# A change to a kernel

A Trainium2 kernel in Tile for eight cores. Each change is traced through the code before it is run; then its result is given, and at the end why.

## The inputs

The reference program's inputs, by name, type and shape, before any split over the cores:

~~~text
x: bfloat16 [64, 32, 256]
ctx_512: bfloat16 [64, 257, 128]
L0_xattn_Wq: bfloat16 [256, 1024]
L0_xattn_Wk: bfloat16 [128, 1024]
L0_xattn_Wv: bfloat16 [128, 1024]
L0_xattn_Wo: bfloat16 [1024, 256]
L0_xattn_bo: bfloat16 [256]
L0_attn_Wq: bfloat16 [256, 256]
L0_attn_bq: bfloat16 [256]
L0_attn_Wk: bfloat16 [256, 256]
L0_attn_bk: bfloat16 [256]
L0_attn_Wv: bfloat16 [256, 256]
L0_attn_bv: bfloat16 [256]
L0_attn_Wo: bfloat16 [256, 256]
L0_attn_bo: bfloat16 [256]
L0_attn_nrope_freq: bfloat16 [1]
L0_ffn_Wr: bfloat16 [8, 256]
L0_ffn_br: bfloat16 [8]
L0_ffn_Wl1: bfloat16 [8, 256, 1024]
L0_ffn_bl1: bfloat16 [8, 1024]
L0_ffn_Wl2: bfloat16 [8, 512, 256]
L0_ffn_bl2: bfloat16 [8, 256]
L0_ffn_biases_N: bfloat16 [8]
~~~

## The kernel

This version passes the check below.

~~~python
import math
import concourse.bass as bass
from concourse import mybir
F32 = mybir.dt.float32
BF16 = mybir.dt.bfloat16
U32 = mybir.dt.uint32
I32 = mybir.dt.int32
AF = mybir.ActivationFunctionType
OP = mybir.AluOpType
AX = mybir.AxisListType
NB = 8
NQ = 32
NK = 257
KT = [(0, 86), (86, 86), (172, 85)]
H = 16
NE = 8
def input_shard_spec():
    s8 = ("core_a", "core_b", "hbm")
    return {"x": (s8, None, None), "ctx_512": (s8, None, None)}
def kernel(tc, ins, outs):
    nc = tc.nc
    x_d, ctx_d = ins["x"], ins["ctx_512"]
    out_d = outs[0]
    P = 128
    import contextlib
    with contextlib.ExitStack() as es:
        wp = es.enter_context(tc.tile_pool(name="wp", bufs=1))
        wk = es.enter_context(tc.tile_pool(name="wk", bufs=2))
        ps = es.enter_context(tc.tile_pool(name="ps", bufs=1, space=bass.MemoryType.PSUM))
        def psS(shape, dt=F32, name="psS"):
            return ps.tile(shape, dt, tag="S", bufs=3, name=name)
        def psT(shape, dt=F32, name="psT"):
            return ps.tile(shape, dt, tag="T", bufs=2, name=name)
        def psO(shape, dt=F32, name="psO"):
            return ps.tile(shape, dt, tag="O", bufs=1, name=name)
        def psM(shape, dt=F32, name="psM", c=0):
            return ps.tile(shape, dt, tag=f"M{c}", bufs=1, name=name)
        frq = wp.tile([P, 1], BF16, name="frq")
        x_sb = wp.tile([P, 2, 256], BF16, name="x_sb")
        wk_sb = wp.tile([P, 1024], BF16, name="wk_sb")
        wq_sb = wp.tile([P, 2, 1024], BF16, name="wq_sb")
        ctx_sb = wp.tile([P, NB, 3, 128], BF16, name="ctx_sb")
        wv_sb = wp.tile([P, 1024], BF16, name="wv_sb")
        wo_sb = wp.tile([P, 8, 256], BF16, name="wo_sb")
        w2_sb = wp.tile([P, 2, 768], BF16, name="w2_sb")
        wo2_sb = wp.tile([P, 2, 256], BF16, name="wo2_sb")
        def load_ctx(eng, kt, hf):
            k0, kn = KT[kt]
            eng.dma_start(out=ctx_sb[:kn, 4 * hf:4 * hf + 4, kt, :], in_=ctx_d[4 * hf:4 * hf + 4, k0:k0 + kn, :].rearrange("b p c -> p b c"))
        brow = wp.tile([1, 256 + 768 + 256], BF16, name="brow")
        rrow = wp.tile([1, 2, 2 * NE], BF16, name="rrow")
        nc.vector.memset(rrow[:], 0.0)
        wr_sb = wp.tile([NE, 256], BF16, name="wr_sb")
        bl1_sb = wp.tile([64, 128], BF16, name="bl1_sb")
        bl2_sb = wp.tile([NE, 256], BF16, name="bl2_sb")
        nc.sync.dma_start(out=x_sb[:], in_=x_d[:, :, :].rearrange("b q d -> (b q) d").rearrange("(h p) d -> p h d", p=P))
        nc.scalar.dma_start(out=frq[:], in_=ins["L0_attn_nrope_freq"][:].unsqueeze(0).to_broadcast([P, 1]))
        nc.sync.dma_start(out=wq_sb[:], in_=ins["L0_xattn_Wq"].rearrange("(k p) n -> p k n", p=P))
        nc.scalar.dma_start(out=wk_sb[:], in_=ins["L0_xattn_Wk"][:, :])
        for kt in range(3):
            load_ctx(nc.sync, kt, 0)
        for kt in range(3):
            load_ctx(nc.sync, kt, 1)
        nc.sync.dma_start(out=wv_sb[:], in_=ins["L0_xattn_Wv"][:, :])
        nc.sync.dma_start(out=wo_sb[:], in_=ins["L0_xattn_Wo"].rearrange("(k p) n -> p k n", p=P))
        nc.sync.dma_start(out=brow[:, 0:256], in_=ins["L0_xattn_bo"][:].unsqueeze(0))
        for i, n in enumerate(["Wq", "Wk", "Wv"]):
            nc.sync.dma_start(out=w2_sb[:, :, i * 256:(i + 1) * 256], in_=ins["L0_attn_" + n].rearrange("(k p) n -> p k n", p=P))
        for off, n in [(256, "L0_attn_bq"), (512, "L0_attn_bk"), (768, "L0_attn_bv"), (1024, "L0_attn_bo")]:
            nc.sync.dma_start(out=brow[:, off:off + 256], in_=ins[n][:].unsqueeze(0))
        nc.sync.dma_start(out=wo2_sb[:], in_=ins["L0_attn_Wo"].rearrange("(k p) n -> p k n", p=P))
        nc.sync.dma_start(out=wr_sb[:], in_=ins["L0_ffn_Wr"][:, :])
        nc.sync.dma_start(out=bl1_sb[:], in_=ins["L0_ffn_bl1"].rearrange("e (k p) -> (e k) p", p=P))
        nc.sync.dma_start(out=rrow[:, 1, NE:2 * NE], in_=ins["L0_ffn_biases_N"][:].unsqueeze(0))
        for a in range(2):
            nc.sync.dma_start(out=rrow[:, 0, a * NE:(a + 1) * NE], in_=ins["L0_ffn_br"][:].unsqueeze(0))
        nc.sync.dma_start(out=bl2_sb[:], in_=ins["L0_ffn_bl2"][:, :])
        wl1_sb, wl2_sb = [], []
        for e in range(NE):
            a = wp.tile([P, 2, 1024], BF16, name=f"wl1_{e}")
            nc.sync.dma_start(out=a[:], in_=ins["L0_ffn_Wl1"][e].rearrange("(k p) n -> p k n", p=P))
            wl1_sb.append(a)
            b = wp.tile([P, 4, 256], BF16, name=f"wl2_{e}")
            nc.sync.dma_start(out=b[:], in_=ins["L0_ffn_Wl2"][e].rearrange("(k p) n -> p k n", p=P))
            wl2_sb.append(b)
        nc.scalar.preload_act_table_set("silu_and_others")
        def make_ident(t, n):
            nc.gpsimd.memset(t, 0.0)
            nc.gpsimd.affine_select(out=t, in_=t, compare_op=OP.not_equal, fill=1.0, base=0, pattern=[[-1, n]], channel_multiplier=1)
        warm = wp.tile([P, 512], BF16, name="warm")
        nc.vector.memset(warm[:], 0.0)
        idb = wp.tile([P, P], BF16, name="idb")
        make_ident(idb[:], P)
        mhalf = wp.tile([P, 2], F32, name="mhalf")
        nc.gpsimd.memset(mhalf[:], -0.5)
        iota_p = wp.tile([P, 1], I32, name="iota_p")
        nc.gpsimd.iota(iota_p[:], pattern=[[0, 1]], base=0, channel_multiplier=1)
        io8i = wp.tile([P, 16], I32, name="io8i")
        nc.gpsimd.iota(io8i[:], pattern=[[1, 16]], base=0, channel_multiplier=0)
        ones_r = wp.tile([1, P], BF16, name="ones_r")
        nc.gpsimd.memset(ones_r[:], 1.0)
        idf = wp.tile([P, P], F32, name="idf")
        make_ident(idf[:], P)
        Pts = []
        for i in range(3):
            t = wp.tile([P, 4, NK + 1], BF16, name=f"Pt{i}")
            nc.gpsimd.memset(t[:, :, NK:NK + 1], 0.0)
            Pts.append(t)
        def layernorm(src, out_ap, tagp):
            st = wk.tile([P, 6], F32, tag=tagp + "st", name="st")
            nc.vector.bn_stats(out=st[:], in_=src)
            mv = wk.tile([P, 2], F32, tag=tagp + "mv", name="mv")
            nc.vector.bn_aggr(out=mv[:], in_=st[:])
            ve = wk.tile([P, 1], F32, tag=tagp + "ve", name="ve")
            nc.vector.tensor_scalar(out=ve[:], in0=mv[:, 1:2], scalar1=1e-5, scalar2=None, op0=OP.add)
            rs = wk.tile([P, 1], F32, tag=tagp + "rs", name="rs")
            nc.gpsimd.tensor_tensor(out=rs[:], in0=ve[:], in1=mhalf[:, 0:1], op=OP.pow)
            yield
            nc.vector.tensor_scalar(out=out_ap, in0=src, scalar1=mv[:, 0:1], scalar2=rs[:, 0:1], op0=OP.subtract, op1=OP.mult)
        def mm(out, lhsT, rhs, start=True, stop=True):
            nc.tensor.matmul(out, lhsT, rhs, start=start, stop=stop)
        ENG = mybir.EngineType
        xn1T = wp.tile([P, 2, 2, P], BF16, name="xn1T")
        wkT = wp.tile([P, 8, P], BF16, name="wkT")
        ctxT = wp.tile([P, NB, NK + 1], BF16, name="ctxT")
        qT = wp.tile([P, 2, 8, P], BF16, name="qT")
        QT = wp.tile([P, NB, H, NQ], BF16, name="QT")
        mv1 = wp.tile([P, 2, 2], F32, name="mv1")
        ve1 = wp.tile([P, 2], F32, name="ve1")
        rs1 = wp.tile([P, 2], F32, name="rs1")
        pos_i = wp.tile([P, 1], I32, name="pos_i")
        posf = wp.tile([P, 1], F32, name="posf")
        io16 = wp.tile([P, 16], F32, name="io16")
        nexp = wp.tile([P, 16], F32, name="nexp")
        base_t = wp.tile([P, 1], F32, name="base_t")
        base_b = wp.tile([P, 16], F32, name="base_b")
        ang = wp.tile([P, 16], F32, name="ang")
        acs = wp.tile([P, 16], F32, name="acs")
        sn = wp.tile([P, 16], F32, name="sn")
        cs = wp.tile([P, 16], F32, name="cs")
        ropeC = wp.tile([P, 2, 16], F32, name="ropeC")
        ropeS = wp.tile([P, 2, 16], F32, name="ropeS")
        mask4f = wp.tile([P, 4], F32, name="mask4f")
        mask4 = wp.tile([P, 4, NQ], BF16, name="mask4")
        def ctx_tr(b):
            pt = psT([P, 3, 86], BF16, name="ctxps")
            for kt, (k0, kn) in enumerate(KT):
                nc.tensor.transpose(pt[:, kt, :kn], ctx_sb[:kn, b, kt, :], idb[:kn, :kn])
            nc.vector.tensor_copy(out=ctxT[:, b, 0:NK], in_=pt[:].rearrange("p a b -> p (a b)")[:, 0:NK])
        def xn_tr(hf):
            xn = wk.tile([P, 256], BF16, tag="xn1", name="xn1")
            nc.vector.tensor_scalar(out=xn[:], in0=x_sb[:, hf, :], scalar1=mv1[:, hf, 0:1], scalar2=rs1[:, hf:hf + 1], op0=OP.subtract, op1=OP.mult)
            pt = psM([P, 2, P], BF16, name="xn1ps")
            for k in range(2):
                nc.tensor.transpose(pt[:, k, :], xn[:, k * P:(k + 1) * P], idb[:])
            nc.vector.tensor_copy(out=xn1T[:, :, hf, :], in_=pt[:])
        def q_proj(hf, g):
            pq = psS([P, 4, P], name="pq")
            for i in range(4):
                for k in range(2):
                    mm(pq[:, i, :], wq_sb[:, k, (4 * g + i) * P:(4 * g + i + 1) * P], xn1T[:, k, hf, :], k == 0, k == 1)
            (nc.scalar.copy if g == 0 else nc.vector.tensor_copy)(out=qT[:, hf, 4 * g:4 * g + 4, :], in_=pq[:])
        def qk_proj(hf, g, par):
            pq = psS([P, 4, P], name="pq2")
            for i in range(4):
                mm(pq[:, i, :], wkT[par * 64:(par + 1) * 64, 4 * g + i, :], qT[par * 64:(par + 1) * 64, hf, 4 * g + i, :])
            dst = QT[:, 4 * hf:4 * hf + 4].rearrange("p b (k two) q -> p two k b q", two=2)[:, par, 4 * g:4 * g + 4]
            src = pq[:].rearrange("p i (b q) -> p i b q", q=NQ)
            if par == 0 and (g, hf) != (0, 0):
                nc.scalar.mul(out=dst, in_=src, mul=0.125)
            else:
                nc.vector.tensor_scalar(out=dst, in0=src, scalar1=0.125, scalar2=None, op0=OP.mult)
        def startup():
            wps = psM([P, 512], name="wps")
            for i in range(8):
                mm(wps[:], warm[:, 0:P], warm[:])
            for hf in range(2):
                st = wk.tile([P, 6], F32, tag="st1", name="st1")
                nc.vector.bn_stats(out=st[:], in_=x_sb[:, hf, :])
                nc.vector.bn_aggr(out=mv1[:, hf, :], in_=st[:])
            nc.vector.tensor_scalar(out=ve1[:], in0=mv1[:, :, 1], scalar1=1e-5, scalar2=None, op0=OP.add)
            nc.gpsimd.tensor_tensor(out=rs1[:], in0=ve1[:], in1=mhalf[:], op=OP.pow)
            nc.scalar.activation(out=base_t[:], in_=frq[:], func=AF.Tanh, scale=0.5)
            nc.vector.tensor_copy(out=io16[:], in_=io8i[:])
            nc.vector.tensor_scalar(out=nexp[:], in0=io16[:], scalar1=-1.0 / 16.0, scalar2=None, op0=OP.mult)
            nc.vector.tensor_scalar(out=base_b[:], in0=base_t[:].to_broadcast([P, 16]), scalar1=1700.0, scalar2=10000.0, op0=OP.mult, op1=OP.add)
            nc.gpsimd.tensor_tensor(out=ang[:], in0=base_b[:], in1=nexp[:], op=OP.pow)
            nc.vector.tensor_scalar(out=pos_i[:], in0=iota_p[:], scalar1=31, scalar2=None, op0=OP.bitwise_and)
            nc.vector.tensor_scalar(out=posf[:], in0=pos_i[:], scalar1=2.0 * math.pi / 31.0, scalar2=None, op0=OP.mult)
            xn_tr(0)
            pt = psT([P, 8, P], BF16, name="wkps")
            for k in range(8):
                nc.tensor.transpose(pt[:, k, :], wk_sb[:, k * P:(k + 1) * P], idb[:])
            q_proj(0, 0)
            nc.vector.tensor_copy(out=wkT[:], in_=pt[:])
            nc.vector.tensor_scalar(out=ang[:], in0=ang[:], scalar1=posf[:, 0:1], scalar2=-math.pi, op0=OP.mult, op1=OP.add)
            PI_ = 3.1415925
            nc.vector.tensor_scalar(out=ang[:], in0=ang[:], scalar1=PI_, scalar2=-PI_, op0=OP.min, op1=OP.max)
            nc.vector.tensor_scalar(out=acs[:], in0=ang[:], scalar1=-1.0, scalar2=None, op0=OP.mult)
            nc.vector.tensor_tensor(out=acs[:], in0=acs[:], in1=ang[:], op=OP.min)
            nc.vector.tensor_scalar(out=acs[:], in0=acs[:], scalar1=math.pi / 2, scalar2=None, op0=OP.add)
            nc.scalar.activation(out=sn[:], in_=ang[:], func=AF.Sin)
            nc.scalar.activation(out=cs[:], in_=acs[:], func=AF.Sin)
            nc.scalar.preload_act_table_set("exp_and_others")
            q_proj(0, 1)
            qk_proj(0, 0, 0)
            qk_proj(0, 0, 1)
            ctx_tr(0)
            qk_proj(0, 1, 0)
            qk_proj(0, 1, 1)
            ctx_tr(1)
        def late_consts():
            for i in range(2):
                nc.vector.tensor_scalar(out=ropeC[:, i, :], in0=cs[:], scalar1=-1.0, scalar2=None, op0=OP.mult)
            nc.vector.tensor_copy(out=ropeS[:, 0, :], in_=sn[:])
            nc.vector.tensor_scalar(out=ropeS[:, 1, :], in0=sn[:], scalar1=-1.0, scalar2=None, op0=OP.mult)
            nc.vector.tensor_reduce(out=mask4f[:], in_=idf[:].rearrange("p (b k) -> p b k", k=32), axis=AX.X, op=OP.add)
            nc.gpsimd.tensor_copy(out=mask4[:], in_=mask4f[:].unsqueeze(2).to_broadcast([P, 4, NQ]))
        x3all = wp.tile([P, 2, 8, 256], BF16, name="x3all")
        wrT = wp.tile([P, 2, 2, NE], BF16, name="wrT")
        bl1T = wp.tile([P, 64], F32, name="bl1T")
        def prep_router():
            pt = psM([P, 2, NE], BF16, name="wrps")
            for k in range(2):
                nc.tensor.transpose(pt[:, k, :], wr_sb[:, k * P:(k + 1) * P], idb[:NE, :NE])
            nc.vector.tensor_copy(out=wrT[:], in_=pt[:].unsqueeze(2).to_broadcast([P, 2, 2, NE]))
            pt = psM([P, 64], BF16, name="blps")
            nc.tensor.transpose(pt[:], bl1_sb[:], idb[:64, :64])
            nc.vector.tensor_copy(out=bl1T[:], in_=pt[:])
        ao = [wp.tile([P, 8, P], BF16, name=f"ao{hf}") for hf in range(2)]
        st = {}
        last_exp, pe_exp = [None], [None]
        def stB(b, t):
            hf, bb = divmod(b, 4)
            Pt = Pts[b % 3]
            if t == 0:
                st[b] = (wk.tile([P, 4], F32, tag="nm", bufs=3, name="nm"), wk.tile([P, 4], F32, tag="sm", bufs=3, name="sm"), wk.tile([P, 4], F32, tag="rc", bufs=3, name="rc"))
            nm, sm, rc = st[b]
            s = psS([P, NK], name="s")
            mm(s[:], QT[:, b, 4 * t:4 * t + 4, :].rearrange("p h q -> p (h q)"), ctxT[:, b, 0:NK])
            nc.vector.tensor_reduce(out=nm[:, t:t + 1], in_=s[:], axis=AX.X, op=OP.max, negate=True)
            last_exp[0] = nc.scalar.activation(out=Pt[:, t, 0:NK], in_=s[:], func=AF.Exp, bias=nm[:, t:t + 1], accum_out=sm[:, t:t + 1])
        def stN(b, u, eng=None):
            Pt = Pts[b % 3]
            nm, sm, rc = st[b]
            t = 2 * u
            nc.vector.reciprocal(out=rc[:, t:t + 2], in_=sm[:, t:t + 2])
            if eng is None:
                nc.gpsimd.tensor_tensor(out=Pt[:, t:t + 2, 0:NK], in0=Pt[:, t:t + 2, 0:NK], in1=rc[:, t:t + 2].unsqueeze(2).to_broadcast([P, 2, NK]), op=OP.mult)
            else:
                for w in range(t, t + 2):
                    nc.vector.tensor_scalar(out=Pt[:, w, 0:NK], in0=Pt[:, w, 0:NK], scalar1=rc[:, w:w + 1], scalar2=None, op0=OP.mult)
        def stC(b, u):
            Pt = Pts[b % 3]
            if u == 0:
                st[b, "PT"] = wk.tile([P, 3, 512], BF16, tag="PT", bufs=2, name="PT")
            pt = psT([86, 3, 256], BF16, name="ptps")
            for t in range(2):
                for kt in range(3):
                    nc.tensor.transpose(pt[:, kt, t * P:(t + 1) * P], Pt[:, 2 * u + t, kt * 86:(kt + 1) * 86], idb[:])
            nc.vector.tensor_copy(out=st[b, "PT"][:86, :, u * 256:(u + 1) * 256], in_=pt[:])
        def stO(b):
            PT = st[b, "PT"]
            o = psO([P, H, NQ], name="o")
            for kt, (k0, kn) in enumerate(KT):
                mm(o[:].rearrange("p h q -> p (h q)"), ctx_sb[:kn, b, kt, :], PT[:kn, kt, :], kt == 0, kt == 2)
            OT = wk.tile([P, H, NQ], BF16, tag="OT", bufs=2, name="OT")
            nc.scalar.copy(out=OT[:], in_=o[:])
            st[b, "OT"] = OT
        def stD(b):
            hf, bb = divmod(b, 4)
            OT = st[b, "OT"]
            pv = psO([P, 8, NQ], name="pv")
            for par in range(2):
                for i in range(8):
                    h = 2 * i + par
                    mm(pv[par * 64:(par + 1) * 64, i, :], wv_sb[:, h * 64:(h + 1) * 64], OT[:, h, :])
            nc.scalar.copy(out=ao[hf][:, :, bb * NQ:(bb + 1) * NQ], in_=pv[:])
        def xattn_gen():
            for i in range(10):
                c = i - 1
                d = i - 2
                if i < 8:
                    stB(i, 0)
                if 0 <= c < 8:
                    stN(c, 1, 1 if c == 7 else None)
                if i < 8:
                    stB(i, 1)
                yield
                if d >= 0:
                    stO(d)
                    yield
                if i < 8:
                    stB(i, 2)
                if 0 <= c < 8:
                    stC(c, 0)
                    yield
                if i < 8:
                    stB(i, 3)
                    stN(i, 0)
                yield
                if d >= 0:
                    stD(d)
                    if d == 3:
                        yield "D3"
                if 0 <= c < 8:
                    stC(c, 1)
                if i + 2 < 8:
                    ctx_tr(i + 2)
                yield
            yield "D7"
        def xproj(hf):
            px = psM([P, 256], name="px", c=hf)
            mm(px[:], ones_r[:], brow[:, 0:256], True, False)
            for k in range(8):
                mm(px[:], ao[hf][:, k, :], wo_sb[:, k, :], False, k == 7)
            x1 = wk.tile([P, 256], F32, tag="x1", name="x1")
            nc.vector.tensor_tensor(out=x1[:], in0=px[:], in1=x_sb[:, hf, :], op=OP.add)
            return x1
        def selfattn(hf, x1):
            xn = wk.tile([P, 256], BF16, tag="xn2", name="xn2")
            yield from layernorm(x1[:], xn[:], "l2")
            yield
            pt = psM([P, 2, P], BF16, name="xn2ps", c=hf)
            for k in range(2):
                nc.tensor.transpose(pt[:, k, :], xn[:, k * P:(k + 1) * P], idb[:])
            xT = wk.tile([P, 2, P], BF16, tag="xn2T", name="xn2T")
            nc.scalar.copy(out=xT[:], in_=pt[:])
            yield
            pqk = psM([P, 8, 64], name="pqk", c=hf)
            pqkf = pqk[:].rearrange("p h d -> p (h d)")
            mm(pqkf, ones_r[:], brow[:, 256:768], True, False)
            for k in range(2):
                mm(pqkf, xT[:, k, :], w2_sb[:, k, 0:512], False, k == 1)
            pv = psM([P, 256], name="pv2", c=hf)
            mm(pv[:], ones_r[:], brow[:, 768:1024], True, False)
            for k in range(2):
                mm(pv[:], xT[:, k, :], w2_sb[:, k, 512:768], False, k == 1)
            v = wk.tile([P, 256], BF16, tag="v", name="v")
            nc.scalar.copy(out=v[:], in_=pv[:])
            qk = wk.tile([P, 8, 64], BF16, tag="qk", name="qk")
            nc.scalar.copy(out=qk[:, :, 0:32], in_=pqk[:, :, 0:32])
            t1 = wk.tile([P, 8, 2, 16], F32, tag="t1", name="t1")
            t2 = wk.tile([P, 8, 2, 16], F32, tag="t2", name="t2")
            sp = pqk[:, :, 32:64].rearrange("p h (t j) -> p h t j", t=2)
            nc.vector.tensor_tensor(out=t1[:], in0=sp, in1=ropeC[:].unsqueeze(1).to_broadcast([P, 8, 2, 16]), op=OP.mult)
            nc.vector.tensor_tensor(out=t2[:], in0=sp[:, :, ::-1, :], in1=ropeS[:].unsqueeze(1).to_broadcast([P, 8, 2, 16]), op=OP.mult)
            nc.vector.tensor_tensor(out=qk[:, :, 32:64].rearrange("p h (t j) -> p h t j", t=2), in0=t1[:], in1=t2[:], op=OP.add)
            yield
            pt = psM([64, 8, P], BF16, name="qkps", c=hf)
            for h in range(8):
                nc.tensor.transpose(pt[:, h, :], qk[:, h, :], idb[:])
            qkT = wk.tile([64, 8, P], BF16, tag="qkT", name="qkT")
            nc.vector.tensor_copy(out=qkT[:, 0:5], in_=pt[:, 0:5])
            nc.scalar.copy(out=qkT[:, 5:8], in_=pt[:, 5:8])
            yield
            sc = psM([P, 4, NQ], name="sc", c=hf)
            for b in range(4):
                for h in range(4):
                    mm(sc[b * 32:(b + 1) * 32, h, :], qkT[:, h, b * 32:(b + 1) * 32], qkT[:, 4 + h, b * 32:(b + 1) * 32])
            mx = wk.tile([P, 4], F32, tag="mx", name="mx")
            nc.vector.tensor_reduce(out=mx[:], in_=sc[:], axis=AX.X, op=OP.max)
            sd = wk.tile([P, 4, NQ], F32, tag="sd", name="sd")
            nc.vector.tensor_tensor(out=sd[:], in0=sc[:], in1=mx[:].unsqueeze(2).to_broadcast([P, 4, NQ]), op=OP.subtract)
            yield
            pe = wk.tile([P, 4, NQ], F32, tag="pe", name="pe")
            if hf == 0:
                pe_exp[0] = nc.scalar.activation(out=pe[:], in_=sd[:], func=AF.Exp, scale=0.125)
            else:
                tt = wk.tile([P, 4, NQ], F32, tag="tt", name="tt")
                nc.scalar.activation(out=tt[:], in_=sd[:], func=AF.Tanh, scale=0.0625)
                dn = wk.tile([P, 4, NQ], F32, tag="dn", name="dn")
                nc.vector.tensor_scalar(out=dn[:], in0=tt[:], scalar1=-1.0, scalar2=1.0, op0=OP.mult, op1=OP.add)
                nc.vector.reciprocal(out=dn[:], in_=dn[:])
                nc.vector.scalar_tensor_tensor(out=pe[:], in0=tt[:], scalar=1.0, in1=dn[:], op0=OP.add, op1=OP.mult)
            yield
            sm = wk.tile([P, 4], F32, tag="sm2", name="sm2")
            nc.vector.tensor_reduce(out=sm[:], in_=pe[:], axis=AX.X, op=OP.add)
            nc.vector.reciprocal(out=sm[:], in_=sm[:])
            at = wk.tile([P, 4, NQ], BF16, tag="at", name="at")
            nc.vector.tensor_tensor(out=at[:], in0=pe[:], in1=sm[:].unsqueeze(2).to_broadcast([P, 4, NQ]), op=OP.mult)
            aT = wk.tile([P, 4, NQ], BF16, tag="aT", name="aT")
            nc.vector.transpose(out=aT[:].rearrange("p h q -> p (h q)"), in_=at[:].rearrange("p h q -> p (h q)"))
            bd = wk.tile([P, 4, 4, NQ], BF16, tag="bd", name="bd")
            nc.vector.tensor_tensor(out=bd[:], in0=aT[:].unsqueeze(2).to_broadcast([P, 4, 4, NQ]), in1=mask4[:].unsqueeze(1).to_broadcast([P, 4, 4, NQ]), op=OP.mult)
            yield
            po = psM([P, 2, P], name="po", c=hf)
            for h in range(4):
                mm(po[(h % 2) * 64:(h % 2) * 64 + 64, h // 2, :], v[:, h * 64:(h + 1) * 64], bd[:, h].rearrange("p b q -> p (b q)"))
            ao = wk.tile([P, 2, P], BF16, tag="ao2", name="ao2")
            nc.scalar.copy(out=ao[:], in_=po[:])
            yield
            px = psM([P, 256], name="px2", c=hf)
            mm(px[:], ones_r[:], brow[:, 1024:1280], True, False)
            for k in range(2):
                mm(px[:], ao[:, k, :], wo2_sb[:, k, :], False, k == 1)
            x2 = wk.tile([P, 256], F32, tag="x2", name="x2")
            nc.vector.tensor_tensor(out=x2[:], in0=px[:], in1=x1[:], op=OP.add)
            return x2
        def router(hf, x2):
            xn = wk.tile([P, 256], F32, tag="xn3", name="xn3")
            yield from layernorm(x2[:], xn[:], "l3")
            yield
            pt = psM([P, 2, P], F32, name="xn3ps", c=hf)
            for k in range(2):
                nc.tensor.transpose(pt[:, k, :], xn[:, k * P:(k + 1) * P], idf[:])
            xTb = wk.tile([P, 2, P], BF16, tag="xn3Tb", name="xn3Tb")
            nc.scalar.copy(out=xTb[:], in_=pt[:])
            xTl = wk.tile([P, 2, P], BF16, tag="xn3Tl", name="xn3Tl")
            nc.vector.tensor_tensor(out=xTl[:], in0=pt[:], in1=xTb[:], op=OP.subtract)
            yield
            pr = psM([P, 2, NE], F32, name="prt", c=hf)
            prf = pr[:].rearrange("p a e -> p (a e)")
            mm(prf, ones_r[:], rrow[:, 0], True, False)
            mm(prf, ones_r[:], rrow[:, 1], False, False)
            for k in range(2):
                mm(prf, xTb[:, k, :], wrT[:, k].rearrange("p a e -> p (a e)"), False, False)
            for k in range(2):
                mm(prf, xTl[:, k, :], wrT[:, k].rearrange("p a e -> p (a e)"), False, k == 1)
            yield
            t8 = wk.tile([P, 8], F32, tag="t8", name="t8")
            nc.vector.max(out=t8[:], in_=pr[:, 1])
            i8 = wk.tile([P, 8], U32, tag="i8", name="i8")
            nc.vector.max_index(out=i8[:], in_max=t8[:], in_values=pr[:, 1])
            if8 = wk.tile([P, 8], F32, tag="if8", name="if8")
            nc.vector.tensor_copy(out=if8[:], in_=i8[:])
            m2 = wk.tile([P, NE], F32, tag="m2", name="m2")
            nc.vector.tensor_scalar(out=m2[:], in0=io16[:, 0:8], scalar1=if8[:, 1:2], scalar2=None, op0=OP.is_equal)
            df = wk.tile([P, NE], F32, tag="df", name="df")
            nc.vector.scalar_tensor_tensor(out=df[:], in0=io16[:, 0:8], scalar=if8[:, 0:1], in1=m2[:], op0=OP.is_equal, op1=OP.subtract)
            dsx = wk.tile([P, NE], F32, tag="dsx", name="dsx")
            ds = wk.tile([P, 1], F32, tag="ds", name="ds")
            nc.vector.scalar_tensor_tensor(out=dsx[:], in0=df[:], scalar=1.0, in1=pr[:, 0], op0=OP.mult, op1=OP.mult, accum_out=ds[:])
            yield
            th = wk.tile([P, 1], F32, tag="th", name="th")
            nc.scalar.activation(out=th[:], in_=ds[:], func=AF.Tanh, scale=0.5)
            yield
            sm = wk.tile([P, NE], F32, tag="sm3", name="sm3")
            nc.vector.scalar_tensor_tensor(out=sm[:], in0=m2[:], scalar=2.0, in1=df[:], op0=OP.mult, op1=OP.add)
            ew = wk.tile([P, NE], BF16, tag="ew", name="ew")
            nc.vector.scalar_tensor_tensor(out=ew[:], in0=df[:], scalar=th[:, 0:1], in1=sm[:], op0=OP.mult, op1=OP.add)
            yield
            G = wk.tile([P, NE, P], BF16, tag="G", name="G")
            for g in range(2):
                pg = psM([P, 4, P], name="pg", c=hf)
                for i in range(4):
                    mm(pg[:, i, :], ew[:, 4 * g + i:4 * g + i + 1].to_broadcast([P, P]), idb[:])
                nc.scalar.mul(out=G[:, 4 * g:4 * g + 4, :], in_=pg[:], mul=0.5)
            yield
            pw = psM([NE, P], BF16, name="pw", c=hf)
            nc.tensor.transpose(pw[:], ew[:], idb[:])
            ewT = wk.tile([NE, P], BF16, tag="ewT", name="ewT")
            nc.vector.tensor_scalar(out=ewT[:], in0=pw[:], scalar1=0.5, scalar2=None, op0=OP.mult)
            return xTb, G, ewT, x2
        def expert_gen(hf, xTb, G, ewT, x2):
            y = (psO if hf == 0 else psM)([P, 256], name="y")
            mm(y[:], ewT[:], bl2_sb[:], True, False)
            pend = []
            def ymm(e, u):
                for k in range(4):
                    mm(y[:], u[:, k, :], wl2_sb[e][:, k, :], False, e == NE - 1 and k == 3)
            for e in range(NE):
                pa = psS([P, 4, P], name="pa")
                sa = wk.tile([P, 4, P], BF16, tag="sa", bufs=3, name="sa")
                sg = wk.tile([P, 4, P], BF16, tag="sg", bufs=3, name="sg")
                u = wk.tile([P, 4, P], BF16, tag="u", bufs=3, name="u")
                pe_bias = False
                nsp = 2 if hf == 0 else 0
                def up(p, off):
                    if pe_bias:
                        c = e * 8 + off
                        mm(p[:].rearrange("p a b -> p (a b)"), bl1_sb[:], idb[:64, c:c + 4].unsqueeze(2).to_broadcast([64, 4, P]), True, False)
                    for i in range(4):
                        for k in range(2):
                            mm(p[:, i, :], wl1_sb[e][:, k, (off + i) * P:(off + i + 1) * P], xTb[:, k, :], k == 0 and not pe_bias, k == 1 and (i == 3 or not pe_bias))
                up(pa, 0)
                if pe_bias:
                    nc.scalar.activation(out=sa[:], in_=pa[:], func=AF.Silu)
                else:
                    for i in range(4):
                        nc.scalar.activation(out=sa[:, i, :], in_=pa[:, i, :], func=AF.Silu, bias=bl1T[:, e * 8 + i:e * 8 + i + 1])
                if hf == 1 and e == NE - 1:
                    nc.vector.tensor_tensor(out=sg[:], in0=sa[:], in1=G[:, e, :].unsqueeze(1).to_broadcast([P, 4, P]), op=OP.mult)
                else:
                    for g in range(2):
                        nc.gpsimd.tensor_tensor(out=sg[:, 2 * g:2 * g + 2], in0=sa[:, 2 * g:2 * g + 2], in1=G[:, e, :].unsqueeze(1).to_broadcast([P, 2, P]), op=OP.mult)
                yield
                pb = psT([P, 4, P], name="pb1")
                up(pb, 4)
                yield
                if len(pend) > 1:
                    ymm(*pend.pop(0))
                if pe_bias:
                    nc.vector.tensor_tensor(out=u[:], in0=pb[:], in1=sg[:], op=OP.mult)
                else:
                    if nsp:
                        bs = wk.tile([P, 2, P], BF16, tag="bs", bufs=3, name="bs")
                        for i in range(nsp):
                            nc.scalar.activation(out=bs[:, i, :], in_=pb[:, i, :], func=AF.Identity, bias=bl1T[:, e * 8 + 4 + i:e * 8 + 5 + i])
                        nc.vector.tensor_tensor(out=u[:, 0:nsp, :], in0=bs[:], in1=sg[:, 0:nsp, :], op=OP.mult)
                    for i in range(nsp, 4):
                        nc.vector.scalar_tensor_tensor(out=u[:, i, :], in0=pb[:, i, :], scalar=bl1T[:, e * 8 + 4 + i:e * 8 + 5 + i], in1=sg[:, i, :], op0=OP.add, op1=OP.mult)
                pend.append((e, u))
                yield
            while pend:
                ymm(*pend.pop(0))
            nc.vector.tensor_tensor(out=x3[hf][:], in0=y[:], in1=x2[:], op=OP.add)
            yield
        x3 = [wp.tile([P, 256], BF16, name=f"x3_{hf}") for hf in range(2)]
        def gather(hf):
            with tc.collective(replica_groups=[list(range(8))], shared_outs=[x3all[:, hf]], sems=1) as cc:
                (recv,) = cc.sems
                cc.remote_dma_broadcast_einops(x3all[:, hf], x3[hf][:], remote_sem=recv, repeat="R p f -> S p R f")
                cc.wait_inc(recv, 16, acquire=[x3all[:, hf]])
            ov = out_d[:, :, :].rearrange("b q d -> (b q) d").rearrange("(r h p) d -> h p r d", h=2, p=P)
            nc.sync.dma_start(out=ov[hf], in_=x3all[:, hf])
        res = {}
        def chain_gen(hf):
            x1 = xproj(hf)
            yield
            x2 = yield from selfattn(hf, x1)
            yield
            res[hf] = yield from router(hf, x2)
        def prep_gen():
            xn_tr(1)
            yield
            for g in range(2):
                q_proj(1, g)
                yield
            for g in range(2):
                for par in range(2):
                    qk_proj(1, g, par)
                    yield
            late_consts()
            yield
            prep_router()
        def merge(main, sides, ratio, until=None):
            cnt = 0
            for tag in main:
                cnt += 1
                if tag is not None:
                    if tag == until:
                        return
                if cnt % ratio == 0 and sides:
                    if next(sides[0], "end") == "end":
                        sides.pop(0)
        def drain(sides):
            while sides:
                for g in list(sides):
                    if next(g, "end") == "end":
                        sides.remove(g)
        with tc.manual_schedule(engines={ENG.PE, ENG.DVE, ENG.Activation, ENG.Pool}):
            startup()
        if True:
            xg = xattn_gen()
            next(xg)
            next(xg)
            sides = [prep_gen()]
            merge(xg, sides, 1, "D3")
            sides.append(chain_gen(0))
            drain(sides)
            sides = []
            merge(xg, sides, 1, "D7")
            c1 = chain_gen(1)
            while 0 not in res:
                pass
            with tc.issue_after(pe_exp[0].ins), tc.issue_after(last_exp[0].ins):
                nc.scalar.preload_act_table_set("silu_and_others")
            drain([c1])
            wp2 = psS([P, 512], name="wp2")
            for i in range(26):
                mm(wp2[:, 0:256].rearrange("p (a b) -> p a b", a=8), warm[:, 0:P], ao[1][:, :, 64:96])
            merge(expert_gen(0, *res[0]), [], 2)
            merge(expert_gen(1, *res[1]), [], 2)
        gather(0)
        gather(1)
~~~

## The check

Each version is built for the chip and then run in the instruction-level simulator with its race detector on. The run must end, and the outputs must be finite and agree with the reference within bounds. A version can fail by a data race, a semaphore race, a deadlock, NaN or inf, wrong values, a read of memory that it has not written, or a refusal by the build. The simulator fills memory that was never written with NaN and refuses most reads of bytes that still belong to an earlier tile. Tile gives a tile its slot at its first write; tiles of one tag take their slots in the order in which the code first writes them, while other ready work may be reordered; a deadlock over slots is found when the kernel is built.

## Change 1, to the kernel above

~~~diff
--- before.py
+++ after.py
@@ -566,11 +566,15 @@
                 pass
             with tc.issue_after(pe_exp[0].ins), tc.issue_after(last_exp[0].ins):
                 nc.scalar.preload_act_table_set("silu_and_others")
-            drain([c1])
+            for _ in range(4):
+                next(c1)
             wp2 = psS([P, 512], name="wp2")
             for i in range(26):
                 mm(wp2[:, 0:256].rearrange("p (a b) -> p a b", a=8), warm[:, 0:P], ao[1][:, :, 64:96])
-            merge(expert_gen(0, *res[0]), [], 2)
+            with tc.manual_schedule(engines={ENG.PE}):
+                s1 = [c1]
+                merge(expert_gen(0, *res[0]), s1, 1)
+                drain(s1)
             merge(expert_gen(1, *res[1]), [], 2)
         gather(0)
         gather(1)
~~~

### Trace

1. The diff has one hunk with three parts.
   - `drain([c1])` becomes four `next(c1)` calls, so chain 1 is only partly emitted before `wp2`.
   - `merge(expert_gen(0, *res[0]), [], 2)` becomes a merge with `s1 = [c1]` at ratio 1, followed by `drain(s1)`.
   - Both now stand inside `tc.manual_schedule(engines={ENG.PE})`. Tags touched: S, T, O and M1 in PSUM, and the two- and three-buffer `wk` tags. No shape or index changes.

2. Yields of `chain_gen(1)`: one after `xproj`; nine in `selfattn` (inside layernorm, after it, then after `xT`, rope, `qkT`, `sd`, `pe`, `bd`, `ao`); one between; eight in `router` (layernorm, after it, `xTl`, `pr`, `ds`, `th`, `ew`, `G`). That is 19, so the twentieth `next` ends it. Four calls emit `xproj`, both layernorm halves and the `xn2ps` transposes with the `xT` copy.

3. Is `res[1]` set before `expert_gen(1, *res[1])`? `expert_gen(0)` yields 3 × 8 + 1 = 25 times, and ratio 1 advances c1 on each. Sixteen calls remain, the last returning "end" and popping it. `res[hf] = yield from router(hf, x2)` runs in that call. `drain(s1)` gets an empty list and returns. The name exists.

4. Do the interleaved generators share a PSUM tag? Expert 0 takes `y` from O, `pa` from S and `pb` from T. Chain 1 takes every tile with `c=hf`, so M1. Expert 1's `y` uses `psM` with c=0, so M0, last used by chain 0's `pw`. Banks are 3 + 2 + 1 + 1 + 1 = 8, as before.

5. Can chain 1's starts damage the long accumulation in `y`? Its first matmul has start True and its last has `e == NE - 1 and k == 3`; many other matmuls now fall between. The Trainium skill's PSUM page states that a first-in-group matmul clears bits only in the bank it writes. No M1, S or T write touches O's bank, so the sum survives.

6. Fixed PE order could deadlock over slots. The sharp place is the fifth `next(c1)`, now inside the block: `pqk` is written to M1, then `pv = psM([P, 256], name="pv2", c=hf)` needs that same single slot before the code reads `pqk`. On PE the `pv2` bias matmul must hold until `pqk` is released. Its readers are `qk[:, :, 0:32]` on ACT and `t1`, `t2` on DVE.

7. Can those readers run while PE holds? They need `pqk`, `ropeC`, `ropeS` and free slots in two-buffer tags whose other use was chain 0. None needs a PE instruction after `pqk`. ACT has `nc.scalar.copy(out=v[:], in_=pv[:])` written before the `qk` copy, but only PE is in the engine set, so ACT may take the ready `qk` copy first. Had ACT been listed, this would be a cycle; as printed it opens.

8. The expert's own slots under PE order: at e=0 and e=1 `pend` does not exceed one before the test, so no `ymm` is emitted. At e=2 `ymm(0)` is emitted before u(2). At e=3 `ymm(1)` precedes u(3), whose slot was u(0)'s, already consumed at e=2. At e=7 `ymm(5)` precedes u(7), in u(4)'s slot, released by `ymm(4)` at e=6. `pb(e)` needs u(e-2) written, whose slot needs `ymm(e-5)`: earlier on PE. `pa(e)` needs Silu of e-3, with `sa` freed by Pool. No wait points forward.

9. Other M1 handoffs: both halves of `pg` are read by `nc.scalar.mul` before the next is written; `pr` is last read by `dsx`, before `pg`; `sc` is read before `po`. Each reader depends on earlier PE work only.

10. `xn3Tb`, `G` and `x2` from chain 0 stay live through expert 0, and `ewT` until the first matmul of `y`, while chain 1 takes the second buffer of each. No third allocation occurs. The activation preload keeps its position and edges, and chain 1's softmax still uses Tanh.

11. Across the block's end, expert 1's S and T tiles follow expert 0's in first-write order, and `y` in M0 needs `ewT` of chain 1, emitted inside the block. No PE instruction within the block depends on expert 1.

12. Numerics and operands are unchanged, and no buffer gains a reader before its writer. The riskiest access is `pv2` waiting on `pqk` with PE pinned; the reader line `qk[:, :, 0:32]` on unpinned ACT, with `t1` and `t2` on DVE, frees the slot. The remaining doubt is how the builder pins PE around a slot wait. A pass is forecast.

Verdict before the run: it passes the check (chance of passing: 79 in 100).

### Result

The version passed the check.

## Why change 1 passed

A near version deadlocked:

~~~text
concourse.bass_interp.DeadlockException: Deadlock detected!
Tile pv2_1186 (needed by I-1187, InstMatmult from kernel.py::121) is waiting for a slot of tag 'M1' of pool 'ps' (bufs=1); all of that tag's slots are held by pqk_1182.
If the tiles on a line above must be live at the same time, raise bufs= for their tag or give some of them another tag.
Core 0, ins I-1188, InstMatmult from kernel.py::121 deadlocked waiting for instruction I-1187, InstMatmult from kernel.py::121 to start in instruction I-1188
Core 0, ins I-1189, InstMatmult from kernel.py::121 deadlocked waiting for instruction I-1188, InstMatmult from kernel.py::121 to start in instruction I-1189
[cut]
~~~

From that version to this one:

~~~diff
--- before.py
+++ after.py
@@ -572,5 +572,5 @@
             for i in range(26):
                 mm(wp2[:, 0:256].rearrange("p (a b) -> p a b", a=8), warm[:, 0:P], ao[1][:, :, 64:96])
-            with tc.manual_schedule(engines={ENG.PE, ENG.DVE, ENG.Activation}):
+            with tc.manual_schedule(engines={ENG.PE}):
                 s1 = [c1]
                 merge(expert_gen(0, *res[0]), s1, 1)
~~~

The place that could most easily have broken is the PSUM tag `M1`, which has one slot. In `selfattn`, `pqk` is written to it. `pv = psM([P, 256], name="pv2", c=hf)` then takes the same slot before the code has read `pqk`. `pv2` can start only after `t1`, `t2` and the copy `qk[:, :, 0:32]` have read `pqk`. In code order, however, `nc.scalar.copy(out=v[:], in_=pv[:])` comes first on ACT, and it needs `pv2`.

The near version pinned ACT in code order with `engines={ENG.PE, ENG.DVE, ENG.Activation}`. The `v` copy therefore stood ahead of the `qk` copy, while PE held at `pv2`. Its message names this slot: `pv2_1186`, needed by I-1187, waits for `M1`, held by `pqk_1182`. That ACT closed the cycle is read from the code, since the cut message names no ACT instruction.

This version pins only PE. ACT may run the ready `qk` copy first, DVE needs nothing from `pv2`, and the slot frees. The deciding rule comes from the code and the slot message: with one slot, every reader of the old tile must be able to run before the next tile's writer. In the kernel before the change, chain 1 ran outside any `manual_schedule`, which protected the same lines.

The trace in hindsight. The forecast was right, and steps 6 and 7 decided it: they found the `pqk`/`pv2` handover on the single `M1` slot, and stated that listing ACT would make a cycle, which the near version's message bears out. The recounts agree: 1 + 9 + 1 + 8 = 19 yields, 20 − 4 = 16 calls left, 3 × 8 + 1 = 25 trips, and 3 + 2 + 1 + 1 + 1 = 8 banks. The `ymm` order in step 8 also recounts, with `ymm(0)` at e=2 and `ymm(5)` at e=7. The doubt in step 12, how the builder pins PE around a slot wait, is settled for this build: PE pinned alone does not deadlock. Behaviour on a chip is not run.

To carry over. When code moves into a fixed-order block, check for each one-slot tag that every reader of the old tile on a pinned engine stands in code order ahead of any instruction on that engine that needs the next tile. An engine left out of the pinned set can still take the ready reader first.
